# A change to a kernel

A Trainium2 kernel in Tile for eight cores. Each change is traced through the code before it is run; then its result is given, and at the end why.

## The inputs

From the reference program:

~~~python
kernel_name = 'mk_macaron_d1_jaxref_r8_9150ee'
~~~

The reference program's inputs, by name, type and shape, before any split over the cores:

~~~text
L0_attn_x: bfloat16 [1, 2048, 128]
L0_attn_Wd_q_w: bfloat16 [128, 64]
L0_attn_Wd_q_b: bfloat16 [64]
L0_attn_Wu_q_w: bfloat16 [64, 128]
L0_attn_Wu_q_b: bfloat16 [128]
L0_attn_Wq_r_w: bfloat16 [64, 128]
L0_attn_Wq_r_b: bfloat16 [128]
L0_attn_Wk_r_w: bfloat16 [128, 128]
L0_attn_Wk_r_b: bfloat16 [128]
L0_attn_Wd_kv_w: bfloat16 [128, 64]
L0_attn_Wd_kv_b: bfloat16 [64]
L0_attn_Wu_k_w: bfloat16 [64, 128]
L0_attn_Wu_k_b: bfloat16 [128]
L0_attn_Wu_v_w: bfloat16 [64, 128]
L0_attn_Wu_v_b: bfloat16 [128]
L0_attn_Wo_w: bfloat16 [128, 128]
L0_attn_Wo_b: bfloat16 [128]
L0_ffn_Wr: bfloat16 [128, 9]
L0_ffn_Wg: bfloat16 [9, 128, 352]
L0_ffn_Wu: bfloat16 [9, 128, 352]
L0_ffn_Wd: bfloat16 [9, 352, 128]
~~~

## The kernel

This version passes the check below.

~~~python
import numpy as np
import concourse.bass as bass
from concourse import mybir
F32 = mybir.dt.float32
F16 = mybir.dt.float16
BF16 = mybir.dt.bfloat16
U32 = mybir.dt.uint32
AF = mybir.ActivationFunctionType
ALU = mybir.AluOpType
PSUM = bass.MemoryType.PSUM
R = 8
P = 128
D = 128
NCH = 2
E = 9
I = 352
H = 16
HD = 8
VW = 9 * H
KVW = P + VW
HSC = 2.0 ** -8
MB = 32
CWS = 0.5 / HSC
ISC = 1.0 / 12.0
GRP = [list(range(R))]
def input_shard_spec():
    return {"L0_attn_x": (None, ("core_a", "core_b", "hbm"), None)}
def _rope_table():
    ids = np.arange(64, dtype=np.float32)
    theta = (np.float32(10000.0) ** (np.float32(-2.0) * ids)) / np.float32(64)
    pos = (
        256 * np.arange(R)[:, None, None]
        + 2 * np.arange(P)[None, None, :]
        + np.arange(NCH)[None, :, None]
    ).astype(np.float32)
    ang = pos[..., None] * theta.astype(np.float32)
    c = np.repeat(np.cos(ang), 2, axis=-1)
    s = np.repeat(np.sin(ang), 2, axis=-1)
    t = np.stack([c, s], axis=1).astype(np.float32)
    return np.ascontiguousarray(t.transpose(4, 0, 1, 2, 3))
def _const_table():
    t = np.zeros((P, P + H + E), np.float32)
    t[:, 0:P] = np.eye(P)
    for p in range(P):
        t[p, P + p // HD] = 1.0
    t[:, P + H :] = np.arange(E)
    return t
class Group:
    def __init__(self, idx, k, p0, n):
        self.idx, self.k, self.p0, self.n = idx, k, p0, n
def kernel(tc, ins, outs):
    nc = tc.nc
    g = {k.replace("L0_", ""): v for k, v in ins.items()}
    out = outs[0]
    rope_d = nc.inline_tensor(_rope_table(), name="rope_tab")
    const_d = nc.inline_tensor(_const_table(), name="const_tab")
    pid = nc.sync.partition_id()
    vpid = nc.vector.partition_id()
    PE, POOL, DVE = mybir.EngineType.PE, mybir.EngineType.Pool, mybir.EngineType.DVE
    groups = [Group(0, 0, 0, 128), Group(1, 1, 0, 64), Group(2, 1, 64, 64)]
    last_g = groups[-1]
    with (
        tc.sbuf_pool(name="const", bufs=1) as cp,
        tc.sbuf_pool(name="work", bufs=1) as wp,
        tc.tile_pool(name="pp", bufs=1, space=PSUM) as pp,
        tc.tile_pool(name="prp", bufs=4) as prp,
        tc.tile_pool(name="hp", bufs=6) as hp,
    ):
        neghalf = cp.tile([P, NCH], F32, name="neghalf")
        warm = cp.tile([P, 1], F32, name="warm")
        zeros = cp.tile([P, 512], F16, name="zeros")
        nc.vector.memset(zeros[:], 0.0)
        x_bf = cp.tile([P, NCH, D], BF16, name="x_bf")
        cst = cp.tile([P, P + H + E], F32, name="cst")
        ident = cst[:, 0:P]
        mask16, iota = cst[:, P : P + H], cst[:, P + H :]
        wr_bf = cp.tile([P, E], BF16, name="wr_bf")
        wr = cp.tile([P, E], F32, name="wr")
        wg = cp.tile([P, E, I], BF16, name="wg")
        wu = cp.tile([P, E, I], BF16, name="wu")
        wd = cp.tile([P, E, 3, D], BF16, name="wd")
        rope = cp.tile([P, 2, NCH, P], F32, name="rope")
        wdq = cp.tile([P, 2, 64], BF16, name="wdq")
        wq2 = cp.tile([64, 2, P], BF16, name="wq2")
        wkv2 = cp.tile([64, 2, P], BF16, name="wkv2")
        wkr = cp.tile([P, P], BF16, name="wkr")
        wo = cp.tile([P, P], BF16, name="wo")
        woeo = cp.tile([64, 2, P], BF16, name="woeo")
        bd = cp.tile([64, 2], BF16, name="bd")
        brow = cp.tile([1, 6, P], BF16, name="brow")
        kv = cp.tile([P, NCH, KVW], F16, name="kv")
        kva = cp.tile([P, R, NCH * KVW], F16, name="kva")
        kvr = [kv] + [cp.tile([P, NCH, KVW], F16, name=f"kvr{j}") for j in range(1, R)]
        maskc = cp.tile([P, H, MB], F16, name="maskc")
        one16 = cp.tile([1, NCH * P], F16, name="one16")
        nc.sync.dma_start(out=x_bf[:], in_=g["attn_x"][0].rearrange("(p k) d -> p k d", k=NCH))
        nc.scalar.dma_start(out=cst[:], in_=const_d[:, :])
        nc.scalar.dma_start(out=wkv2[:, 0], in_=g["attn_Wu_k_w"][:, :])
        nc.scalar.dma_start(out=wkv2[:, 1], in_=g["attn_Wu_v_w"][:, :])
        for a, b in ((0, 2), (2, 5), (5, 9)):
            nc.sync.dma_start(out=wg[:, a:b], in_=g["ffn_Wg"][a:b].rearrange("e h i -> h e i"))
            nc.sync.dma_start(out=wu[:, a:b], in_=g["ffn_Wu"][a:b].rearrange("e h i -> h e i"))
            nc.sync.dma_start(
                out=wd[:, a:b, 0:2], in_=g["ffn_Wd"][a:b, 0:256, :].rearrange("e (p k) d -> p e k d", k=2)
            )
            nc.sync.dma_start(out=wd[32:128, a:b, 2], in_=g["ffn_Wd"][a:b, 256:352, :].rearrange("e p d -> p e d"))
        nc.sync.dma_start(out=rope[:], in_=rope_d[:, bass.ds(pid, 1)].rearrange("f r c k p -> f (r c) k p"))
        nc.sync.dma_start(out=bd[:, 0:1], in_=g["attn_Wd_q_b"].rearrange("(p o) -> p o", o=1))
        nc.sync.dma_start(out=bd[:, 1:2], in_=g["attn_Wd_kv_b"].rearrange("(p o) -> p o", o=1))
        for par in range(2):
            nc.sync.dma_start(
                out=woeo[:, par],
                in_=g["attn_Wo_w"].rearrange("(i par d) o -> par i d o", par=2, d=HD)[par],
            )
        def layernorm(x, xn, n, tag):
            st = wp.tile([P, 6], F32, name=f"st{tag}")
            mv = wp.tile([P, 2], F32, name=f"mv{tag}")
            nc.vector.bn_stats(out=st[0:n], in_=x)
            nc.vector.bn_aggr(out=mv[0:n], in_=st[0:n])
            ve = wp.tile([P, 1], F32, name=f"ve{tag}")
            nc.vector.tensor_scalar_add(ve[0:n], mv[0:n, 1:2], 1e-5)
            rs = wp.tile([P, 1], F32, name=f"rs{tag}")
            nc.gpsimd.tensor_tensor(out=rs[0:n], in0=ve[0:n], in1=neghalf[0:n, 0:1], op=ALU.pow)
            yield
            nc.vector.tensor_scalar(
                out=xn, in0=x, scalar1=mv[0:n, 0:1], scalar2=rs[0:n], op0=ALU.subtract, op1=ALU.mult
            )
        def router(xnT32, cw, n, tag):
            lg = pp.tile([P, E], F32, name="lg", tag="misc")
            nc.tensor.matmul(lg[0:n], lhsT=xnT32, rhs=wr[:], start=True, stop=True)
            yield
            mx = wp.tile([P, 8], F32, name=f"mx{tag}")
            nc.vector.max(out=mx[0:n], in_=lg[0:n])
            d = wp.tile([P, 1], F32, name=f"d{tag}")
            nc.vector.tensor_sub(d[0:n], mx[0:n, 0:1], mx[0:n, 1:2])
            th = wp.tile([P, 1], F32, name=f"th{tag}")
            nc.scalar.activation(out=th[0:n], in_=d[0:n], func=AF.Tanh, scale=0.5)
            ix = wp.tile([P, 8], U32, name=f"ix{tag}")
            nc.vector.max_index(out=ix[0:n], in_max=mx[0:n], in_values=lg[0:n])
            ixf = wp.tile([P, 2], F32, name=f"ixf{tag}")
            nc.vector.tensor_copy(ixf[0:n], ix[0:n, 0:2])
            yield
            w = wp.tile([P, 2], F32, name=f"w{tag}")
            for j, s in ((0, 0.5), (1, -0.5)):
                nc.vector.tensor_scalar(
                    out=w[0:n, j : j + 1], in0=th[0:n], scalar1=s * CWS, scalar2=0.5 * CWS, op0=ALU.mult, op1=ALU.add
                )
            c2 = wp.tile([P, 2, E], F32, name=f"c2{tag}")
            for j in range(2):
                nc.vector.tensor_scalar(
                    out=c2[0:n, j], in0=iota[0:n], scalar1=ixf[0:n, j : j + 1], scalar2=w[0:n, j : j + 1],
                    op0=ALU.is_equal, op1=ALU.mult,
                )
            nc.vector.tensor_add(cw, c2[0:n, 0], c2[0:n, 1])
        def transposes(xn, xnT32, xnT16, n):
            tp = pp.tile([P, P], F32, name="tp", tag="misc")
            nc.tensor.transpose(tp[:, 0:n], xn, ident[0:n, 0:n])
            yield
            nc.vector.tensor_copy(xnT16, tp[:, 0:n])
            if xnT32 is not None:
                nc.vector.tensor_copy(xnT32, tp[:, 0:n])
        mark = {}
        def layernorm2(x, xn, tag):
            st = wp.tile([P, NCH, 6], F32, name=f"st{tag}")
            mv = wp.tile([P, NCH, 2], F32, name=f"mv{tag}")
            for k in range(NCH):
                nc.vector.bn_stats(out=st[:, k], in_=x[:, k])
                nc.vector.bn_aggr(out=mv[:, k], in_=st[:, k])
            ve = wp.tile([P, NCH], F32, name=f"ve{tag}")
            nc.vector.tensor_scalar_add(ve[:], mv[:, :, 1], 1e-5)
            rs = wp.tile([P, NCH], F32, name=f"rs{tag}")
            mark[tag] = nc.gpsimd.tensor_tensor(out=rs[:], in0=ve[:], in1=neghalf[:], op=ALU.pow)
            for k in range(NCH):
                nc.vector.tensor_scalar(
                    out=xn[:, k], in0=x[:, k], scalar1=mv[:, k, 0:1], scalar2=rs[:, k : k + 1],
                    op0=ALU.subtract, op1=ALU.mult,
                )
        def router2(xnT32, cw, tag):
            lg = pp.tile([P, NCH, E], F32, name="lg", tag="misc")
            mx = wp.tile([P, NCH, 8], F32, name=f"mx{tag}")
            ix = wp.tile([P, NCH, 8], U32, name=f"ix{tag}")
            for k in range(NCH):
                nc.tensor.matmul(lg[:, k], lhsT=xnT32[:, k], rhs=wr[:], start=True, stop=True)
            for k in range(NCH):
                nc.vector.max(out=mx[:, k], in_=lg[:, k])
            d = wp.tile([P, NCH], F32, name=f"d{tag}")
            nc.vector.tensor_sub(d[:], mx[:, :, 0], mx[:, :, 1])
            th = wp.tile([P, NCH], F32, name=f"th{tag}")
            nc.scalar.activation(out=th[:], in_=d[:], func=AF.Tanh, scale=0.5)
            for k in range(NCH):
                nc.vector.max_index(out=ix[:, k], in_max=mx[:, k], in_values=lg[:, k])
            ixf = wp.tile([P, NCH, 2], F32, name=f"ixf{tag}")
            nc.vector.tensor_copy(ixf[:], ix[:, :, 0:2])
            w = wp.tile([P, NCH, 2], F32, name=f"w{tag}")
            for j, s in ((0, 0.5), (1, -0.5)):
                nc.vector.tensor_scalar(
                    out=w[:, :, j], in0=th[:], scalar1=s * CWS, scalar2=0.5 * CWS, op0=ALU.mult, op1=ALU.add
                )
            c2 = wp.tile([P, NCH, 2, E], F32, name=f"c2{tag}")
            for k in range(NCH):
                nc.vector.tensor_tensor(
                    out=c2[:, k], in0=iota.unsqueeze(1).to_broadcast([P, 2, E]),
                    in1=ixf[:, k].unsqueeze(2).to_broadcast([P, 2, E]), op=ALU.is_equal,
                )
                nc.vector.tensor_tensor(
                    out=c2[:, k], in0=c2[:, k], in1=w[:, k].unsqueeze(2).to_broadcast([P, 2, E]), op=ALU.mult
                )
            nc.vector.tensor_add(cw[:], c2[:, :, 0], c2[:, :, 1])
        def transposes2(xn, xnT32, xnT16):
            tp = pp.tile([P, NCH, P], F32, name="tp", tag="misc")
            for k in range(NCH):
                nc.tensor.transpose(tp[:, k], xn[:, k], ident)
            nc.vector.tensor_copy(xnT16[:], tp[:])
            if xnT32 is not None:
                nc.scalar.copy(xnT32[:], tp[:])
        def ffn1(gu, yt, xnT16, cw, x, xo, route):
            rhs = xnT16[:].rearrange("p k t -> p (k t)")
            items = [(e, kk) for e in range(E) for kk in range(3)]
            hid = {}
            accp = wp.tile([P, NCH, D], F32, name="accp")
            acc = wp.tile([P, NCH, D], F32, name="accd")
            T = NCH * P
            def group(its):
                w = len(its) * T
                gp, up = gu()
                for s, (e, kk) in enumerate(its):
                    for wt, dst in ((wg, gp), (wu, up)):
                        lhs = wt[:, e, kk:256:2] if kk < 2 else wt[:, e, 224:352]
                        mark[e] = nc.tensor.matmul(dst[:, s * T : (s + 1) * T], lhsT=lhs, rhs=rhs, start=True, stop=True)
                h = hp.tile([P, 512], F16, name="h1", tag="h1")
                sl = hp.tile([P, 512], F32, name="sl1", tag="sl1")
                nc.scalar.activation(out=sl[:, 0:w], in_=gp[:, 0:w], func=AF.Silu)
                nc.vector.scalar_tensor_tensor(
                    out=h[:, 0:w], in0=up[:, 0:w], scalar=HSC, in1=sl[:, 0:w], op0=ALU.mult, op1=ALU.mult
                )
                for s, it in enumerate(its):
                    hid[it] = (h, s * T)
            def down(e):
                yb = yt()
                y = yb[:, 0 : NCH * D].rearrange("p (k d) -> p k d", k=NCH)
                for k in range(NCH):
                    for kk in range(3):
                        h, off = hid[(e, kk)]
                        mark["down"] = nc.tensor.matmul(
                            y[:, k], lhsT=h[:, off + k * P : off + (k + 1) * P], rhs=wd[:, e, kk], start=kk == 0, stop=kk == 2
                        )
                if e % 2 == 0 and e < E - 1:
                    tmp = hp.tile([P, NCH, D], F32, name="tmp", tag="tmp")
                    for k in range(NCH):
                        nc.scalar.activation(out=tmp[:, k], in_=y[:, k], func=AF.Copy, scale=cw[:, k, e : e + 1])
                    nc.gpsimd.tensor_add(accp[:], (x if e == 0 else accp)[:], tmp[:])
                else:
                    for k in range(NCH):
                        if e == 1:
                            nc.vector.tensor_scalar_mul(acc[:, k], y[:, k], cw[:, k, e : e + 1])
                        else:
                            nc.vector.scalar_tensor_tensor(
                                out=(xo if e == E - 1 else acc)[:, k], in0=y[:, k], scalar=cw[:, k, e : e + 1],
                                in1=acc[:, k], op0=ALU.mult, op1=ALU.add,
                            )
                        if e == E - 2:
                            nc.vector.tensor_add(acc[:, k], acc[:, k], accp[:, k])
            done = 0
            ready = 0
            for i in range(0, 27, 2):
                its = items[i : i + 2]
                group(its)
                if i == 2:
                    route()
                while done < ready:
                    down(done)
                    done += 1
                ready = (i + len(its)) // 3
            while done < E:
                down(done)
                done += 1
        def ffn(gu, yt, rhs, cw, x, acc, last, n, early, tag, W):
            per = W // n
            viaP = (0, 1, 3, 4) if early else ()
            items = [(e, kk) for e in range(E) for kk in range(3)]
            hid = {}
            accp = wp.tile([P, D], F32, name=f"accp{tag}")[0:n] if early else None
            first = {"p": x, "d": None if early else x}
            def group(its):
                w = len(its) * n
                gp, up = gu()
                for s, (e, kk) in enumerate(its):
                    for wt, dst in ((wg, gp), (wu, up)):
                        lhs = wt[:, e, kk:256:2] if kk < 2 else wt[:, e, 224:352]
                        mark[e] = nc.tensor.matmul(dst[:, s * n : (s + 1) * n], lhsT=lhs, rhs=rhs, start=True, stop=True)
                h = hp.tile([P, W], F16, name="h", tag=f"h{tag}")
                sl = hp.tile([P, W], F32, name="sl", tag=f"sl{W}")
                if early:
                    nc.scalar.activation(out=sl[:, 0:w], in_=gp[:, 0:w], func=AF.Silu)
                else:
                    th = hp.tile([P, W], F32, name="th", tag="th")
                    nc.scalar.activation(out=th[:, 0:w], in_=gp[:, 0:w], func=AF.Tanh, scale=0.5)
                def hidden():
                    if not early:
                        nc.vector.scalar_tensor_tensor(
                            out=sl[:, 0:w], in0=th[:, 0:w], scalar=1.0, in1=gp[:, 0:w], op0=ALU.add, op1=ALU.mult
                        )
                    nc.vector.scalar_tensor_tensor(
                        out=h[:, 0:w], in0=up[:, 0:w], scalar=HSC if early else 0.5 * HSC, in1=sl[:, 0:w],
                        op0=ALU.mult, op1=ALU.mult,
                    )
                    for s, it in enumerate(its):
                        hid[it] = (h, s * n)
                return hidden
            def down(e):
                y = yt()
                for kk in range(3):
                    h, off = hid[(e, kk)]
                    nc.tensor.matmul(y[0:n], lhsT=h[:, off : off + n], rhs=wd[:, e, kk], start=kk == 0, stop=kk == 2)
                if e in viaP:
                    tmp = hp.tile([P, D], F32, name="tmp", tag="tmp")
                    nc.scalar.activation(out=tmp[0:n], in_=y[0:n], func=AF.Copy, scale=cw[:, e : e + 1])
                    nc.gpsimd.tensor_add(accp, first["p"], tmp[0:n])
                    first["p"] = accp
                    return None
                def add():
                    if first["d"] is None:
                        nc.vector.tensor_scalar_mul(acc, y[0:n], cw[:, e : e + 1])
                    else:
                        nc.vector.scalar_tensor_tensor(
                            out=last if e == E - 1 else acc, in0=y[0:n], scalar=cw[:, e : e + 1],
                            in1=first["d"], op0=ALU.mult, op1=ALU.add,
                        )
                    first["d"] = acc
                    if early and e == 6:
                        nc.vector.tensor_add(acc, acc, accp)
                return add
            late, done = [], 0
            for i in range(0, 27, per):
                h = group(items[i : i + per])
                todo, late = late, [h]
                while (done, 2) in hid:
                    f = down(done)
                    if f:
                        late.append(f)
                    done += 1
                for f in todo:
                    f()
                yield
            while late or done < E:
                todo, late = late, []
                for f in todo:
                    f()
                while done < E and (done, 2) in hid:
                    f = down(done)
                    if f:
                        late.append(f)
                    done += 1
                    yield
        def run(gen, n=None):
            for i, _ in enumerate(gen):
                if n is not None and i + 1 >= n:
                    return
        def weave(main, filler, n):
            for _ in main:
                run(filler, n)
        xn = cp.tile([P, NCH, D], F32, name="xn")
        xnT32 = cp.tile([P, NCH, P], F32, name="xnT32")
        xnT16 = cp.tile([P, NCH, P], F16, name="xnT16")
        cw = cp.tile([P, NCH, E], F32, name="cw")
        x1 = cp.tile([P, NCH, D], F32, name="x1")
        x1n = cp.tile([P, NCH, D], F16, name="x1n")
        x1nT = cp.tile([P, NCH, P], F16, name="x1nT")
        q16 = cp.tile([P, NCH, P], F16, name="q16")
        for G in groups:
            i, n = G.idx, G.n
            G.qm = cp.tile([P, H, n], F16, name=f"qm{i}")
            G.x2 = cp.tile([P, D], F32, name=f"x2_{i}")
            G.x3 = cp.tile([P, D], F32, name=f"x3_{i}")
            G.xn = cp.tile([P, D], F32, name=f"xn_{i}")
            G.xnT32 = cp.tile([P, n], F32, name=f"xnT32_{i}")
            G.xnT16 = cp.tile([P, n], F16, name=f"xnT16_{i}")
            G.cw = cp.tile([P, E], F32, name=f"cw_{i}")
            G.xo = cp.tile([n, D], BF16, name=f"xo_{i}")
            G.every = cp.tile([n, R, D], BF16, name=f"every_{i}")
            if G.p0:
                G.x1t = cp.tile([n, D], F32, name=f"x1t_{i}")
                G.x1b = G.x1t[:]
            else:
                G.x1b = x1[0:n, G.k]
        wq_all = cp.tile([P, 3, P], F16, name="wq_all")
        wk_all = cp.tile([P, 3, P], F16, name="wk_all")
        wv = cp.tile([P, P], F16, name="wv")
        bq = cp.tile([1, 3, P], F16, name="bq")
        bk = cp.tile([1, P], F16, name="bk")
        bks = cp.tile([1, P], BF16, name="bks")
        bv = cp.tile([1, P], F16, name="bv")
        ident16 = cp.tile([P, P], F16, name="ident16")
        identb = cp.tile([P, P], BF16, name="identb")
        def swap_cols(dst, src):
            d2 = dst.rearrange("p (i two) -> p i two", two=2)
            s2 = src.rearrange("p (i two) -> p i two", two=2)
            nc.gpsimd.tensor_scalar_mul(d2[:, :, 0], s2[:, :, 1], -1.0)
            nc.gpsimd.tensor_copy(d2[:, :, 1], s2[:, :, 0])
        def fold():
            tq = pp.tile([64, 2, P], BF16, name="tq", tag="misc")
            nc.tensor.transpose(tq[:, 0], wdq[:, 0], identb[:])
            nc.tensor.transpose(tq[:, 1], wdq[:, 1], identb[:])
            wdT = cp.tile([64, 2, P], BF16, name="wdT")
            nc.scalar.copy(wdT[:], tq[:])
            yield
            f2 = pp.tile([P, 2, P], F32, name="f2", tag="misc")
            nc.tensor.matmul(f2[:].rearrange("p a b -> p (a b)"), lhsT=wdT[:, 1], rhs=wkv2[:].rearrange("p a b -> p (a b)"), start=True, stop=True)
            nc.scalar.copy(wk_all[:, 0], f2[:, 0])
            nc.scalar.copy(wv[:], f2[:, 1])
            yield
            f1 = pp.tile([P, 2, P], F32, name="f1", tag="misc")
            nc.tensor.matmul(f1[:].rearrange("p a b -> p (a b)"), lhsT=wdT[:, 0], rhs=wq2[:].rearrange("p a b -> p (a b)"), start=True, stop=True)
            nc.scalar.copy(wq_all[:, 0:2], f1[:])
            swap_cols(wq_all[:, 2], wq_all[:, 1])
            yield
        def fold_bias():
            b1 = pp.tile([1, 4, P], F32, name="b1", tag="misc")
            for n, wt in ((0, wq2), (1, wkv2)):
                o = b1[:, 2 * n : 2 * n + 2].rearrange("p a b -> p (a b)")
                nc.tensor.matmul(o, lhsT=bd[:, n : n + 1], rhs=wt[:].rearrange("p a b -> p (a b)"), start=n == 0, stop=False, skip_group_check=True)
                nc.tensor.matmul(
                    o, lhsT=one16[:, 0:1], rhs=brow[:, 2 * n : 2 * n + 2].rearrange("p a b -> p (a b)"), start=False, stop=n == 1,
                    skip_group_check=True,
                )
            nc.scalar.copy(bq[:, 0:2], b1[:, 0:2])
            nc.scalar.copy(bk[:], b1[:, 2])
            nc.scalar.copy(bv[:], b1[:, 3])
            qr2, qs2 = (a.rearrange("p (i two) -> p i two", two=2) for a in (b1[:, 1], bq[:, 2]))
            nc.scalar.mul(qs2[:, :, 0], qr2[:, :, 1], -1.0)
            nc.scalar.copy(qs2[:, :, 1], qr2[:, :, 0])
        def rot_bias(b, o3, w):
            for i, (o, first) in zip((1, 2, 0), o3):
                nc.tensor.matmul(o, lhsT=b[i], rhs=one16[:, 0:w], start=first, stop=False, skip_group_check=True)
        def rot_proj(wall, k0, k1, o3):
            tok = x1nT[:, k0:k1].rearrange("p k t -> p (k t)")
            for i, (o, _) in zip((1, 2, 0), o3):
                nc.tensor.matmul(o, lhsT=wall[:, i], rhs=tok, start=False, stop=i != 0, skip_group_check=True)
        def rot_mul(rs, k0, k1, tag):
            t = hp.tile([P, 2, (k1 - k0) * P], F16, name="t", tag=tag)
            nc.vector.tensor_tensor(
                out=t[:].rearrange("p a (k t) -> p a k t", t=P), in0=rs.rearrange("p (a k t) -> p a k t", a=2, t=P),
                in1=rope[:, :, k0:k1], op=ALU.mult,
            )
            return t
        def rot_add(t, c, dst, copy):
            for i in range(2):
                nc.tensor.matmul(c, lhsT=ident16[:], rhs=t[:, i], start=False, stop=i == 1, skip_group_check=True)
            copy(dst, c.rearrange("p (k t) -> p k t", t=P))
        def rot_sum(rs, c, k0, k1, dst, tag, copy):
            rot_add(rot_mul(rs, k0, k1, tag), c, dst, copy)
        def masked(G):
            hh, nb = 1024 // G.n, G.n // MB
            for a in range(0, H, hh):
                nc.vector.tensor_tensor(
                    out=G.qm[:, a : a + hh].rearrange("p h (b t) -> p h b t", t=MB),
                    in0=q16[:, G.k, G.p0 : G.p0 + G.n].rearrange("p (b t) -> p b t", t=MB).unsqueeze(1).to_broadcast([P, hh, nb, MB]),
                    in1=maskc[:, a : a + hh].unsqueeze(2).to_broadcast([P, hh, nb, MB]), op=ALU.mult,
                )
        def q_outs(t):
            return [(t[:, 0:P], True), (t[:, P : 2 * P], False), (t[:, 2 * P : 3 * P], False)]
        def qkv(cc, ga, up, y):
            warm3 = cp.tile([P, 1], F32, name="warm3")
            nc.scalar.activation(out=warm3[:], in_=x1[:, 0, 0:1], func=AF.Exp, scale=0.0)
            krs, kc, qt, vp = up(), up()[:, 0 : NCH * P], up(), ga()[:, 0 : NCH * P]
            k3 = [(krs[:, 0:256], True), (krs[:, 256:512], False), (kc, True)]
            rot_bias((bk[:], brow[:, 4], bks[:]), k3, NCH * P)
            rot_bias([bq[:, i] for i in range(3)], q_outs(qt), P)
            for k in range(NCH):
                nc.tensor.matmul(vp[:, k * P : (k + 1) * P], lhsT=one16[:, 0:P], rhs=bv[:], start=k == 0, stop=False, skip_group_check=True)
            layernorm2(x1, x1n, "b")
            for G in groups:
                if G.p0:
                    nc.sync.dma_start(out=G.x1t[:], in_=x1[G.p0 : G.p0 + G.n, G.k])
            tp = pp.tile([P, NCH, P], F16, name="tpb", tag="misc")
            for k in range(NCH):
                nc.tensor.transpose(tp[:, k], x1n[:, k], ident16[:])
            nc.vector.tensor_copy(x1nT[:], tp[:])
            rot_proj(wq_all, 0, 1, q_outs(qt))
            rot_proj(wk_all, 0, NCH, k3)
            for k in range(NCH):
                nc.tensor.matmul(vp[:, k * P : (k + 1) * P], lhsT=x1nT[:, k], rhs=wv[:], start=False, stop=True, skip_group_check=True)
            rot_sum(qt[:, 0 : 2 * P], qt[:, 2 * P : 3 * P], 0, 1, q16[:, 0:1], "t1", nc.scalar.copy)
            rot_sum(krs, kc, 0, NCH, kv[:, :, 0:P], "t2", nc.scalar.copy)
            for k in range(NCH):
                nc.scalar.copy(
                    kv[:, k, P:KVW].rearrange("p (h d) -> p h d", d=9)[:, :, 0:8],
                    vp[:, k * P : (k + 1) * P].rearrange("p (h d) -> p h d", d=8),
                )
            inc = cc.remote_dma_broadcast_einops(
                kva[:], kv[:].rearrange("p k f -> p (k f)"), remote_sem=cc.sems[0], repeat="R p f -> S p R f"
            )
            cc.wait_inc(cc.sems[0], inc, acquire=[kva[:]])
            masked(groups[0])
            qt2 = y()
            rot_bias([bq[:, i] for i in range(3)], q_outs(qt2), P)
            rot_proj(wq_all, 1, 2, q_outs(qt2))
            t = rot_mul(qt2[:, 0 : 2 * P], 1, 2, "t1")
            def rest():
                rot_add(t, qt2[:, 2 * P : 3 * P], q16[:, 1:2], nc.vector.tensor_copy)
                for G in groups[1:]:
                    masked(G)
            return rest
        def by_distance(j):
            nc.vector.tensor_copy(
                kvr[j][:].rearrange("p k f -> p (k f)"),
                kva[:, bass.ds((vpid + j) & 7, 1)].rearrange("p r f -> p (r f)"),
            )
        def attend(sp, steps, hook):
            pend = []
            last = {st[0].idx: i for i, st in enumerate(steps)}
            def scores(G, j, kc, h0):
                nh = 1024 // G.n
                sc = sp.tile([P, 2, 512], F32, name="sc", tag="sc")
                for jj in range(2):
                    a = h0 + jj * nh // 2
                    mm = nc.tensor.matmul(
                        sc[:, jj], lhsT=kvr[j][:, kc, 0:P],
                        rhs=G.qm[:, a : a + nh // 2].rearrange("p c t -> p (c t)"), start=True, stop=True,
                    )
                mark["sc"] = mm
                pr = prp.tile([P, 1024], BF16, name="pr", tag="pr")
                nc.scalar.activation(out=pr[:], in_=sc[:].rearrange("p a b -> p (a b)"), func=AF.Exp, scale=ISC)
                return pr
            def values(i, pr):
                G, j, kc, h0 = steps[i]
                m = P // G.n
                for s in range(8):
                    c0 = 9 * (h0 + m * s)
                    nc.tensor.matmul(
                        G.O[:, c0 : c0 + 9 * m], lhsT=pr[:, s * P : (s + 1) * P], rhs=kvr[j][:, kc, P + c0 : P + c0 + 9 * m],
                        start=i == 0 and s == 0, stop=i >= last[G.idx] - (G.n == P), skip_group_check=True,
                    )
            for i in range(len(steps) + 2):
                if i < len(steps):
                    pend.append(scores(*steps[i]))
                if i >= 2:
                    with tc.issue_after(mark["sc"].ins):
                        values(i - 2, pend.pop(0))
                        hook(i - 2)
        def finish(G):
            n, i, m = G.n, G.idx, P // G.n
            Ov = G.O[:].rearrange("p (i j d) -> p i j d", j=m, d=9)
            rc = wp.tile([P, H // m, 1], F32, name=f"rc{i}")
            at = wp.tile([P, H // m, HD], F16, name=f"at{i}")
            for j in range(m):
                rows = slice(j * n, (j + 1) * n)
                nc.vector.reciprocal(rc[rows], Ov[rows, :, j, 8:9])
                nc.vector.tensor_tensor(
                    out=at[rows], in0=Ov[rows, :, j, 0:8], in1=rc[rows].to_broadcast([n, H // m, HD]), op=ALU.mult
                )
            yield
            f = P // m
            tp = pp.tile([P, P], F16, name="atp", tag="misc")
            nc.tensor.transpose(tp[0:f], at[:].rearrange("p h d -> p (h d)"), ident16[:])
            aT = wp.tile([P, P], F16, name=f"aT{i}")
            nc.vector.tensor_copy(aT[0:f], tp[0:f])
            yield
            yo = pp.tile([P, P], F32, name="yo", tag="misc")
            nc.tensor.matmul(yo[0:n], lhsT=one16[:, 0:n], rhs=brow[:, 5], start=True, stop=False)
            for j in range(m):
                nc.tensor.matmul(
                    yo[0:n], lhsT=aT[0:f, j * n : (j + 1) * n], rhs=wo[:] if m == 1 else woeo[:, j],
                    start=False, stop=j == m - 1,
                )
            nc.vector.tensor_add(G.x2[0:n], G.x1b, yo[0:n])
            yield from layernorm(G.x2[0:n], G.xn[0:n], n, f"c{i}")
            yield
            run(transposes(G.xn[0:n], G.xnT32[:], G.xnT16[:], n))
            yield
            run(router(G.xnT32[:], G.cw[0:n], n, f"c{i}"))
        def ffn2(G, gu, yt, early, W):
            n = G.n
            return ffn(gu, yt, G.xnT16[:], G.cw[0:n], G.x2[0:n], G.x3[0:n], G.xo[:], n, early, G.idx, W)
        def send(cc, G, sem):
            inc = cc.remote_dma_broadcast_einops(G.every[:], G.xo[:], remote_sem=sem, repeat="R p f -> S p R f")
            cc.wait_inc(sem, inc, acquire=[G.every[:]])
            nc.sync.dma_start(
                out=out[0].rearrange("(r p k) d -> k p r d", r=R, k=NCH)[G.k, G.p0 : G.p0 + G.n], in_=G.every[:]
            )
        def slots(pool, tag, shape):
            def f():
                t = pool.tile([P] + shape, F32, name=tag, tag=tag)
                return (t[:, 0], t[:, 1]) if shape == [2, 256] or shape == [2, 512] else t[:]
            return f
        shared = [kva[:]] + [G.every[:] for G in groups]
        with tc.collective(replica_groups=GRP, shared_outs=shared, sems=1 + len(groups)) as cc:
            with tc.manual_schedule(engines={POOL}):
                nc.gpsimd.memset(neghalf[:], -0.5)
                nc.gpsimd.memset(warm[:], 0.0)
                nc.gpsimd.dma_start(out=wr_bf[:], in_=g["ffn_Wr"][:, :])
                nc.gpsimd.dma_start(out=wdq[:, 0], in_=g["attn_Wd_q_w"][:, :])
                nc.gpsimd.dma_start(out=wdq[:, 1], in_=g["attn_Wd_kv_w"][:, :])
                warm2 = cp.tile([P, 1], F32, name="warm2")
                nc.scalar.activation(out=warm2[:], in_=warm[:], func=AF.Silu)
                layernorm2(x_bf, xn, "a")
                nc.vector.memset(one16[:], 1.0)
                nc.vector.memset(wd[0:32, :, 2], 0.0)
                nc.vector.memset(kv[:], 1.0)
                nc.gpsimd.dma_start(out=wkr[:], in_=g["attn_Wk_r_w"][:, :])
                nc.gpsimd.dma_start(out=wq2[:, 0], in_=g["attn_Wu_q_w"][:, :])
                nc.gpsimd.dma_start(out=wq2[:, 1], in_=g["attn_Wq_r_w"][:, :])
                for n, k in enumerate(("Wu_q_b", "Wq_r_b", "Wu_k_b", "Wu_v_b", "Wk_r_b", "Wo_b")):
                    nc.gpsimd.dma_start(out=brow[:, n], in_=g["attn_" + k].rearrange("(o p) -> o p", o=1))
                nc.gpsimd.dma_start(out=wo[:], in_=g["attn_Wo_w"][:, :])
                nc.gpsimd.tensor_copy(maskc[:], mask16.unsqueeze(2).to_broadcast([P, H, MB]))
                swap_cols(bks[:], brow[:, 4])
                nc.gpsimd.tensor_copy(wk_all[:, 1], wkr[:])
                swap_cols(wk_all[:, 2], wk_all[:, 1])
            with (
                tc.tile_pool(name="pga", bufs=2, space=PSUM) as pga,
                tc.tile_pool(name="pup", bufs=3, space=PSUM) as pup,
                tc.tile_pool(name="py", bufs=2, space=PSUM) as py,
            ):
                ga, up, y2 = slots(pga, "ga", [512]), slots(pup, "up", [512]), slots(py, "y", [512])
                for i in range(9):
                    nc.tensor.matmul(ga(), lhsT=zeros[:, 0:P], rhs=zeros[:], start=True, stop=True)
                nc.scalar.copy(identb[:], ident)
                nc.scalar.copy(wr[:], wr_bf[:])
                transposes2(xn, xnT32, xnT16)
                nc.scalar.copy(ident16[:], ident)
                ffn1(lambda: (ga(), up()), y2, xnT16, cw, x_bf, x1, lambda: router2(xnT32, cw, "a"))
                with tc.issue_after(mark[6].ins):
                    run(fold())
                with tc.issue_after(mark["down"].ins):
                    fold_bias()
                    for i in range(6):
                        nc.tensor.matmul(ga(), lhsT=zeros[:, 0:P], rhs=zeros[:], start=True, stop=True)
                rest = qkv(cc, ga, up, y2)
            with tc.tile_pool(name="pso", bufs=1, space=PSUM) as op:
                O = op.tile([P, 3, VW], F32, name="O")
                for G in groups:
                    G.O = O[:, G.idx]
                fin = [finish(G) for G in groups]
                with (
                    tc.tile_pool(name="psc", bufs=2, space=PSUM) as sp,
                    tc.tile_pool(name="pgn", bufs=2, space=PSUM) as pgn,
                ):
                    gu, yt = slots(pgn, "gu", [2, 256]), slots(pp, "misc", [D])
                    def tiles(G, j):
                        nh = 1024 // G.n
                        return [(G, j, kc, h0) for kc in range(NCH) for h0 in range(0, H, nh)]
                    early = groups[:-1]
                    steps = [st for G in early for st in tiles(G, 0)]
                    steps += [st for G in early for j in range(1, R) for st in tiles(G, j)]
                    steps += [st for j in range(R) for st in tiles(last_g, j)]
                    done = {G.idx: max(i for i, st in enumerate(steps) if st[0] is G) for G in groups}
                    own = sum(st[1] == 0 and st[0] is not last_g for st in steps)
                    f2 = [ffn2(G, gu, yt, False, 256) for G in early]
                    ready, sent = [0], [0]
                    def fill():
                        if sent[0] < ready[0] and next(f2[sent[0]], "end") == "end":
                            if sent[0] < len(early) - 1:
                                send(cc, early[sent[0]], cc.sems[1 + sent[0]])
                            sent[0] += 1
                    def hook(i):
                        if i == 0:
                            rest()
                        if i >= 2 and i - 1 < R:
                            by_distance(i - 1)
                        if ready[0] < len(early) and i >= done[ready[0]]:
                            if next(fin[ready[0]], "end") == "end":
                                ready[0] += 1
                        fill()
                    attend(sp, steps, hook)
                    while sent[0] < len(early):
                        fill()
                with (
                    tc.tile_pool(name="ptg", bufs=2, space=PSUM) as ptg,
                    tc.tile_pool(name="pty", bufs=2, space=PSUM) as pty,
                ):
                    warm4 = cp.tile([P, 1], F32, name="warm4")
                    nc.scalar.activation(out=warm4[:], in_=warm[:], func=AF.Silu)
                    run(fin[-1])
                    send(cc, early[-1], cc.sems[len(early)])
                    run(ffn2(last_g, slots(ptg, "gu", [2, 512]), slots(pty, "y", [D]), True, 512))
                    send(cc, last_g, cc.sems[len(groups)])
~~~

## The check

Each version is built for the chip and then run in the instruction-level simulator with its race detector on. The run must end, and the outputs must be finite and agree with the reference within bounds. A version can fail by a data race, a semaphore race, a deadlock, NaN or inf, wrong values, a read of memory that it has not written, or a refusal by the build. The simulator fills memory that was never written with NaN and refuses most reads of bytes that still belong to an earlier tile. Tile gives a tile its slot at its first write; tiles of one tag take their slots in the order in which the code first writes them, while other ready work may be reordered; a deadlock over slots is found when the kernel is built.

## Change 1, to the kernel above

~~~diff
--- before.py
+++ after.py
@@ -520,7 +520,7 @@
                     )
                 mark["sc"] = mm
                 pr = prp.tile([P, 1024], BF16, name="pr", tag="pr")
-                nc.scalar.activation(out=pr[:], in_=sc[:].rearrange("p a b -> p (a b)"), func=AF.Exp, scale=ISC)
+                mark["exp"] = nc.scalar.activation(out=pr[:], in_=sc[:].rearrange("p a b -> p (a b)"), func=AF.Exp, scale=ISC)
                 return pr
             def values(i, pr):
                 G, j, kc, h0 = steps[i]
@@ -559,7 +559,7 @@
             yo = pp.tile([P, P], F32, name="yo", tag="misc")
             nc.tensor.matmul(yo[0:n], lhsT=one16[:, 0:n], rhs=brow[:, 5], start=True, stop=False)
             for j in range(m):
-                nc.tensor.matmul(
+                mark["wo"] = nc.tensor.matmul(
                     yo[0:n], lhsT=aT[0:f, j * n : (j + 1) * n], rhs=wo[:] if m == 1 else woeo[:, j],
                     start=False, stop=j == m - 1,
                 )
@@ -632,20 +632,11 @@
                 for G in groups:
                     G.O = O[:, G.idx]
                 fin = [finish(G) for G in groups]
-                with (
-                    tc.tile_pool(name="psc", bufs=2, space=PSUM) as sp,
-                    tc.tile_pool(name="pgn", bufs=2, space=PSUM) as pgn,
-                ):
-                    gu, yt = slots(pgn, "gu", [2, 256]), slots(pp, "misc", [D])
-                    def tiles(G, j):
-                        nh = 1024 // G.n
-                        return [(G, j, kc, h0) for kc in range(NCH) for h0 in range(0, H, nh)]
-                    early = groups[:-1]
-                    steps = [st for G in early for st in tiles(G, 0)]
-                    steps += [st for G in early for j in range(1, R) for st in tiles(G, j)]
-                    steps += [st for j in range(R) for st in tiles(last_g, j)]
-                    done = {G.idx: max(i for i, st in enumerate(steps) if st[0] is G) for G in groups}
-                    own = sum(st[1] == 0 and st[0] is not last_g for st in steps)
+                early = groups[:-1]
+                with tc.tile_pool(name="pgn", bufs=2, space=PSUM) as pgn:
+                    gu, misc = slots(pgn, "gu", [2, 256]), slots(pp, "misc", [D])
+                    tail = []
+                    yt = lambda: gu()[0][:, 0:D] if tail else misc()
                     f2 = [ffn2(G, gu, yt, False, 256) for G in early]
                     ready, sent = [0], [0]
                     def fill():
@@ -653,25 +644,42 @@
                             if sent[0] < len(early) - 1:
                                 send(cc, early[sent[0]], cc.sems[1 + sent[0]])
                             sent[0] += 1
-                    def hook(i):
-                        if i == 0:
-                            rest()
-                        if i >= 2 and i - 1 < R:
-                            by_distance(i - 1)
-                        if ready[0] < len(early) and i >= done[ready[0]]:
-                            if next(fin[ready[0]], "end") == "end":
-                                ready[0] += 1
-                        fill()
-                    attend(sp, steps, hook)
-                    while sent[0] < len(early):
-                        fill()
-                with (
-                    tc.tile_pool(name="ptg", bufs=2, space=PSUM) as ptg,
-                    tc.tile_pool(name="pty", bufs=2, space=PSUM) as pty,
-                ):
-                    warm4 = cp.tile([P, 1], F32, name="warm4")
-                    nc.scalar.activation(out=warm4[:], in_=warm[:], func=AF.Silu)
-                    run(fin[-1])
-                    send(cc, early[-1], cc.sems[len(early)])
-                    run(ffn2(last_g, slots(ptg, "gu", [2, 512]), slots(pty, "y", [D]), True, 512))
-                    send(cc, last_g, cc.sems[len(groups)])
+                    with tc.tile_pool(name="psc", bufs=2, space=PSUM) as sp:
+                        def tiles(G, j):
+                            nh = 1024 // G.n
+                            return [(G, j, kc, h0) for kc in range(NCH) for h0 in range(0, H, nh)]
+                        steps = [st for G in early for st in tiles(G, 0)]
+                        steps += [st for G in early for j in range(1, R) for st in tiles(G, j)]
+                        steps += [st for j in range(R) for st in tiles(last_g, j)]
+                        done = {G.idx: max(i for i, st in enumerate(steps) if st[0] is G) for G in groups}
+                        def hook(i):
+                            if i == 0:
+                                rest()
+                            if i >= 2 and i - 1 < R:
+                                by_distance(i - 1)
+                            if ready[0] < len(early) and i >= done[ready[0]]:
+                                if next(fin[ready[0]], "end") == "end":
+                                    ready[0] += 1
+                            fill()
+                        attend(sp, steps, hook)
+                    with tc.tile_pool(name="ptg", bufs=4, space=PSUM) as ptg:
+                        tail.append(True)
+                        tgu = slots(ptg, "tg", [2, 256])
+                        warm4 = cp.tile([P, 1], F32, name="warm4")
+                        with tc.issue_after(mark["exp"].ins):
+                            w4 = nc.scalar.activation(out=warm4[:], in_=warm[:], func=AF.Silu)
+                        with tc.issue_after(w4.ins):
+                            for i, _ in enumerate(fin[-1]):
+                                if sent[0] < len(early):
+                                    fill()
+                                if i == 2:
+                                    with tc.issue_after(mark["wo"].ins):
+                                        for _ in range(5):
+                                            nc.tensor.matmul(
+                                                tgu()[0], lhsT=zeros[:, 0:P], rhs=zeros[:, 0:256], start=True, stop=True
+                                            )
+                            while sent[0] < len(early):
+                                fill()
+                        send(cc, early[-1], cc.sems[len(early)])
+                        run(ffn2(last_g, tgu, yt, True, 256))
+                        send(cc, last_g, cc.sems[len(groups)])
~~~

### Trace

1. The hunks, in order.
 - Hunk 1 stores the `Exp` activation of `scores` in `mark["exp"]`.
 - Hunk 2 stores the output-projection matmul of `finish` in `mark["wo"]`.
 - Hunk 3 moves `early` up, opens `pgn` (tag "gu", 2 slots of [2,256] F32) outside `psc`, and makes `yt` a lambda: `misc` while `tail` is empty, otherwise `gu()[0][:, 0:D]`. It drops the unused `own`.
 - Hunk 4 nests `psc`, then opens `ptg` (tag "tg", 4 slots of [2,256]) after `psc` closes. It removes `ptg`/`pty` with [2,512] and [D]. It places `warm4` by `issue_after`, mixes the rest of `f2` into `fin[-1]`, adds five zero matmuls into "tg", and runs the last group with `W=256` on `tgu` and `yt`.

2. PSUM banks. `pp` has one tag, "misc", so 1 bank. `O` is 3×144×4 = 1728 B, so 1 bank. "gu" is 2×256×4 = 2048 B, 1 bank in each of 2 slots. "sc" is 2×512×4 = 4096 B, 2 banks in each of 2 slots, 4 in all. The sum is 8 during attention. Afterwards `ptg` takes 4 banks of 2048 B in place of `psc`, and the sum is 8 again. The Trainium skill's PSUM page gives 8 banks per partition, so both totals fit exactly. Pools close innermost first: `psc`, `ptg`, `pgn`.

3. SBUF. With W=256 the last group uses tags "h2" [P,256] F16 and "sl256", which the early groups already use. "h2" is halved and "sl512" disappears. Use falls.

4. How far is `f2` when attention ends? Tiles per j are 4 for group 0, 2 for group 1 and 2 for group 2. There are 6 own steps, then 28 + 14, then 16: 64 in total. `done[0]` = 33 and `done[1]` = 47. `finish` yields five times (at, aT, inside `layernorm`, two more), so the sixth call ends it. `ready` becomes 1 at hook 38 and 2 at hook 52.
 Group 0's `ffn` has per=2 and 14 trips, at hooks 38 to 51. `down(8)` yields at hook 52, and the end comes at hook 53 with its send. Group 1 has per=4 and 7 trips, at hooks 54 to 60. Its last main trip leaves `done`=6, so downs 6, 7, 8 yield at hooks 61, 62, 63. What remains is the three adds.

5. Can group 1's FFN take its y tiles from "gu" while its gate tiles sit there? All its downs happened at hooks up to 63, before `tail.append(True)`, so they used `misc`. The first tail `fill()` runs only the adds of experts 6, 7, 8 and returns "end". `sent[0]` is then 1 = `len(early) - 1`, so no send is made there, and it becomes 2. The later `while sent[0] < len(early)` does nothing. `send(cc, early[-1], cc.sems[len(early)])` follows with semaphore 2, after `xo_1` is written. The lambda's `gu` branch therefore serves only the last group.

6. Does the single "misc" slot lock? y6, y7, y8 are first written in that order, and y7 needs the add of expert 6, traced in the tail after `next(fin[-1])` has traced the reciprocal. That add reads y6, `cw` and `acc` and depends on no later y. The reciprocal needs the last values matmuls, which need probabilities and `kvr`, not "misc". Neither chain points back to y7, and ready work may pass a waiting matmul. The next "misc" tile, `atp`, is written in the second trip, after the adds in code. No cycle forms.

7. The ordering edges. `with tc.issue_after(mark["exp"].ins)` puts the Silu behind the last `Exp`, both ScalarE. `w4` reads `warm`, written by the Pool memset at the start, and writes `warm4`; nothing inside its block feeds it. Inside `issue_after(w4.ins)` the ScalarE instruction is the `Tanh` of the router; group 1's adds are VectorE. The edges run forward only. The nested block ties PE instructions to `mark["wo"]`. Whether nested blocks stack is not shown by the code; since the two edges concern different engines, either reading leaves a legal order.

8. Is `mark["wo"]` the right matmul at `i == 2`? `fin[-1]` yields after `at` (i=0), after `aT` (i=1), and inside `layernorm` after the `yo` matmuls (i=2). It then names group 2's last `yo` matmul. It would only be an ordering (NoSync) edge, with no wait, in any case.

9. The five dummy matmuls: `tgu()[0]` is `t[:, 0]`, [128,256] F32; `zeros[:, 0:P]` and `zeros[:, 0:256]` are F16, memset at the start in a `const` tile never rewritten. Output is 256 columns, inside one bank. The fifth tile takes the first one's slot, whose only accessor is the first dummy matmul, so it frees itself. Nothing reads the tiles, as with the `ga()` warmers. Their banks belonged to "sc" tiles; Tile orders the new writes behind the `Exp` reads.

10. Last group's gate and up tiles: `per` = 256//64 = 4, 7 trips, the last with 3 items. Four items × 64 = 256 columns fill each half of one bank. Every gate and up matmul is `start=True, stop=True`. The Trainium skill's PSUM page says the first-matmul flag clears bits over the whole bank but not data, and no matmul here accumulates onto a partial sum, so sharing a bank between gate and up loses nothing. Silu reads the bank after all matmuls of the trip; Tile serializes same-bank accesses of two engines. A tile lives until `hidden()` one trip later, so about two are live among 4 slots.

11. Last group's y tiles: "gu" now holds only y. Trip g sees hidden tiles of groups up to g−2. Trip 2 has items 0–3, so down 0; trip 3 has 0–7, so down 1; trip 4 has 0–11, downs 2 and 3; trip 5 has 0–15, down 4; trip 6 has 0–19, down 5. The tail does 6, 7, 8. y8 needs y6's slot, released by an add traced later, but that add depends on the `acc` chain (2, 5) and `accp`, not on y8. No cycle. The first y waits for group 1's gate tiles, whose last readers are `hidden` calls at hooks 60 and 61. Step 4 shows those already traced.

12. Shapes and arithmetic: `gu()[0][:, 0:D]` is [128,128]; `y[0:n]` is [64,128] with `lhsT=h[:, off:off+64]`. `accp` receives experts 0, 1, 3, 4 in order and is added at e == 6, after down 4 was traced; `acc` begins at 2 because `first["d"]` is None. Expert 8 writes `xo`. "h2" has 6 slots for 7 tiles; the seventh needs the first one's readers, downs 0 and 1, already traced at trip 3. Only grouping changes, not products.

13. Names: `early` is set before `f2`, and `fill` and `tiles` are defined before `attend`. `yt` and `gu` exist before use. The collective sends use semaphores 1, 2, 3 in the same order as earlier, each with its own `every` buffer.

14. Weighing: the riskiest access is the y tile drawn from "gu", which could mix with gate tiles in two slots. It is closed by the hook count: group 1's downs end at hook 63, before `tail.append(True)`, and the last group's gates use `tgu`. Even mixed, the blocking `hidden` would not depend on the waiting y. Banks total exactly 8 in both phases. The remaining doubt is the nested `issue_after`. The forecast is a pass.

Verdict before the run: it passes the check (chance of passing: 88 in 100).

### Result

The version deadlocked.

~~~text
concourse.bass_interp.DeadlockException: Deadlock detected!
Core 0, ins I-644, BassTilePoolBoundary (release boundary of pool py) from kernel.py::613 deadlocked waiting for instruction I-680, InstMatmult from kernel.py::448 to complete in instruction I-644
Core 0, ins I-644, BassTilePoolBoundary (release boundary of pool py) from kernel.py::613 deadlocked waiting for instruction I-681, InstMatmult from kernel.py::448 to complete in instruction I-644
Core 0, ins I-644, BassTilePoolBoundary (release boundary of pool py) from kernel.py::613 deadlocked waiting for instruction I-682, InstTensorCopy from kernel.py::449 to complete in instruction I-644
Core 0, ins I-654, BassTilePoolBoundary (alloc boundary of pool psc) from kernel.py::647 deadlocked waiting for instruction I-644, BassTilePoolBoundary (release boundary of pool py) from kernel.py::613 to complete in instruction I-654
Core 0, ins I-658, InstMatmult from kernel.py::517 deadlocked waiting for instruction I-654, BassTilePoolBoundary (alloc boundary of pool psc) from kernel.py::647 to complete in instruction I-658
Core 0, ins I-659, InstMatmult from kernel.py::517 deadlocked waiting for instruction I-654, BassTilePoolBoundary (alloc boundary of pool psc) from kernel.py::647 to complete in instruction I-659
Core 0, ins I-659, InstMatmult from kernel.py::517 deadlocked waiting for instruction I-658, InstMatmult from kernel.py::517 to start in instruction I-659
Core 0, ins I-661, InstActivation from kernel.py::523 deadlocked waiting for instruction I-659, InstMatmult from kernel.py::517 to complete in instruction I-661
Core 0, ins I-661, InstActivation from kernel.py::523 deadlocked waiting for instruction I-654, BassTilePoolBound
~~~

## Trying a fix

The message, cut at its end, says that the alloc boundary of `psc` (I-654) waits for the release of `py` (I-644), which waits for I-680 to I-682: the two matmuls and the copy of `rot_add`. They use `qt2`, a `py` tile, and are traced by `rest()` at hook 0, behind the scores I-658 and I-659, which need `psc`. With pools stacked, `pp` has bank 0, `pga` 1-2, `pup` 3-5, `py` 6-7. Before the change `O` had 1, `psc` 2-5, `pgn` 6-7. Hunk 3 opens `pgn` before `psc`, so `pgn` gets 2-3 and `psc` 4-7, over `py`. A repair must put `py` under `pgn` alone, whose first tile comes after `rest()`. Calling `rest()` earlier would also do, but would give up its overlap with the scores. Opening `py` first and `pgn` before `pso` keeps both.

~~~diff
--- before.py
+++ after.py
@@ -609,7 +609,7 @@
                 swap_cols(wk_all[:, 2], wk_all[:, 1])
             with (
+                tc.tile_pool(name="py", bufs=2, space=PSUM) as py,
                 tc.tile_pool(name="pga", bufs=2, space=PSUM) as pga,
                 tc.tile_pool(name="pup", bufs=3, space=PSUM) as pup,
-                tc.tile_pool(name="py", bufs=2, space=PSUM) as py,
             ):
                 ga, up, y2 = slots(pga, "ga", [512]), slots(pup, "up", [512]), slots(py, "y", [512])
@@ -628,11 +628,11 @@
                         nc.tensor.matmul(ga(), lhsT=zeros[:, 0:P], rhs=zeros[:], start=True, stop=True)
                 rest = qkv(cc, ga, up, y2)
-            with tc.tile_pool(name="pso", bufs=1, space=PSUM) as op:
-                O = op.tile([P, 3, VW], F32, name="O")
-                for G in groups:
-                    G.O = O[:, G.idx]
+            with tc.tile_pool(name="pgn", bufs=2, space=PSUM) as pgn:
                 fin = [finish(G) for G in groups]
                 early = groups[:-1]
-                with tc.tile_pool(name="pgn", bufs=2, space=PSUM) as pgn:
+                with tc.tile_pool(name="pso", bufs=1, space=PSUM) as op:
+                    O = op.tile([P, 3, VW], F32, name="O")
+                    for G in groups:
+                        G.O = O[:, G.idx]
                     gu, misc = slots(pgn, "gu", [2, 256]), slots(pp, "misc", [D])
                     tail = []
~~~

Stacked again, `py` and `pgn` both take banks 1-2, `pga` 3-4, `pup` 5-7, `O` 3 and `psc` 4-7. So `O` and `psc` wait only for `pga` and `pup`, whose work is traced before the scores, as in the passing kernel. Both totals stay at 8 banks, and `finish` reads `G.O` only when run. The risk is a fault hidden in the tail, such as the single "misc" slot or the nested `issue_after`. A pass is likely. Chance of passing: 83 in 100.

The patched version passed the check.

The run confirms that reordering the pools removes the cycle; it tests neither the bank numbers nor either half of the reorder alone, and the patched version was not run on a chip. The patch cures the fault and gives up no part of the change and no overlap that the code shows. "A repair must put `py` under `pgn` alone" is too strong: the try itself allows an earlier `rest()`, and `qt2` could come from a pool that `psc` does not cover.

## Why change 1 failed

The deciding rule is in the message and the code: a pool's release waits for every accessor of its tiles, and by default a pool laid over its banks waits for that release. The exact layout is inferred, but the message confirms which pool waits for which.

What makes the wait a cycle is an edge. `hook(0)` calls `rest()` inside `with tc.issue_after(mark["sc"].ins)`, so its matmuls follow a `scores` matmul. The printed message is cut before the waits of I-680 and I-681, so this link is read from the code.

Before the change, the pool that waited for `py` was `pgn`, whose first tile is drawn at hook 38. `rest()` had long been free to finish by then.

On a chip. The build stops while the instructions are being ordered, so no program exists and nothing reaches a chip.

The trace in hindsight. Step 2 stopped short: "The sum is 8 during attention" and "both totals fit exactly" are true, but it only added banks and never asked which earlier pool's banks each new pool inherits once `pgn` opens before `psc`. No step visited `qt2 = y()` or the `rest()` that outlives `py`.

Step 7's "The edges run forward only" looked at the edges the diff adds and missed the existing `with tc.issue_after(mark["sc"].ins)` around `hook(i - 2)`. That edge now belongs to the cycle.

The printed code showed what was needed to suspect it: 1+2+3+2 banks before attention, 1+1+2+4 in opening order after it, the late call in `if i == 0: rest()`, and the edge around it.

Step 14 named the "gu" y tiles as the riskiest access and the nested `issue_after` as the doubt. The patched version keeps both as they were and passes. The recounts of hooks 38, 53 and 63 in step 4 hold, and so do the trips in step 11.

To carry over. When a change alters the order or the sizes of the PSUM pools, lay out the banks before and after, and check whether a pool now sits over one whose tile is still used by instructions traced later. Follow every dependency of those instructions, `issue_after` edges included, and see whether one leads back to a user of the new pool.
